# A change to a kernel

A Trainium2 kernel in Tile for eight cores. Each change is traced through the code before it is run; then its result is given, and at the end why.

## The inputs

From the reference program:

~~~python
kernel_name = 'mk_xattn_ffn_d1_seqx_r8_dc5aec'
~~~

The reference program's inputs, by name, type and shape, before any split over the cores:

~~~text
x: bfloat16 [8, 128, 256]
ctx_2048: bfloat16 [8, 128, 256]
mask_Bx1x2048_fk1: bfloat16 [8, 1, 256]
L0_xattn_Wq: bfloat16 [128, 128]
L0_xattn_bq: bfloat16 [128]
L0_xattn_Wk: bfloat16 [128, 128]
L0_xattn_bk: bfloat16 [128]
L0_xattn_Wv: bfloat16 [128, 128]
L0_xattn_bv: bfloat16 [128]
L0_ffn_w_gate: bfloat16 [1024, 256]
L0_ffn_w_up: bfloat16 [1024, 256]
L0_ffn_w_down: bfloat16 [256, 1024]
~~~

## The kernel

This version passes the check below.

~~~python
import numpy as np
from concourse import mybir
from concourse.libnrt import PhysicalAddress, get_dma_mask_from_physical, logical_to_physical_core_id
F32 = mybir.dt.float32
BF16 = mybir.dt.bfloat16
U16 = mybir.dt.uint16
ACT = mybir.ActivationFunctionType
OP = mybir.AluOpType
AX = mybir.AxisListType
ALL = ("core_a", "core_b", "hbm")
P = 128
def input_shard_spec():
    return {
        "x": (ALL, None, None),
        "ctx_2048": (ALL, None, None),
        "mask_Bx1x2048_fk1": (ALL, None, None),
        "L0_ffn_w_gate": (ALL, None),
        "L0_ffn_w_up": (ALL, None),
        "L0_ffn_w_down": (None, ALL),
    }
def _quant(nc, pool, src, K, B, frac_c, clip, outs, tagp):
    ee = pool.tile([P, K, B], BF16, name=tagp + "_ee")
    nc.vector.tensor_single_scalar(ee[:].bitcast(U16), src.bitcast(U16), 0x7F80, OP.bitwise_and)
    yield
    eb = pool.tile([P, B], BF16, name=tagp + "_eb")
    nc.vector.tensor_reduce(eb[:], ee[:].rearrange("p k b -> p b k"), axis=AX.X, op=OP.max)
    yield
    e2 = pool.tile([P, K, B], BF16, name=tagp + "_e2")
    nc.vector.tensor_scalar_mul(e2[:], ee[:], frac_c)
    yield
    cl = pool.tile([P, 3, B], BF16, name=tagp + "_cl")
    nc.vector.tensor_scalar_mul(cl[:, 0], eb[:], frac_c * 0.25)
    nc.vector.tensor_scalar_mul(cl[:, 1], eb[:], clip * 0.25)
    nc.vector.tensor_scalar_mul(cl[:, 2], eb[:], -clip * 0.25)
    yield
    def bc(i):
        return cl[:, i].unsqueeze(1).to_broadcast([P, K, B])
    nc.vector.tensor_tensor(e2[:], e2[:], bc(0), op=OP.max)
    yield
    t = pool.tile([P, K, B], BF16, name=tagp + "_t")
    nc.vector.tensor_tensor(t[:], src, e2[:], op=OP.add)
    yield
    nc.vector.tensor_tensor(t[:], t[:], e2[:], op=OP.subtract)
    yield
    nc.vector.tensor_tensor(t[:], t[:], bc(1), op=OP.min)
    yield
    for lo, C, out in outs:
        nc.vector.tensor_tensor(
            out.rearrange("p c k b -> p k c b"),
            t[:, :, 4 * lo : 4 * lo + 4 * C].rearrange("p k (c b) -> p k c b", b=4),
            cl[:, 2, 4 * lo : 4 * lo + 4 * C].rearrange("p (c b) -> p c b", b=4).unsqueeze(1).to_broadcast([P, K, C, 4]),
            op=OP.max,
        )
        yield
def kernel(tc, ins, outs):
    nc = tc.nc
    cst_np = np.zeros((P, P + 8), np.uint16)
    cst_np[:, 0:P] = np.eye(P, dtype=np.float32).view(np.uint32) >> 16
    mask_np = np.zeros((P, 4), np.float32)
    for c in range(P):
        mask_np[c, (c // 8) % 4] = 1.0
    cst_np[:, P:] = mask_np.view(np.uint16)
    cst_d = nc.inline_tensor(cst_np, name="cst")
    with (
        tc.sbuf_pool(name="sb", bufs=1) as sb,
        tc.sbuf_pool(name="pp", bufs=3) as pp,
        tc.psum_pool(name="ps1", bufs=1) as ps1,
        tc.manual_schedule(),
    ):
        _body(tc, nc, ins, outs[0], cst_d, sb, pp, ps1)
def _body(tc, nc, ins, out, cst_d, sb, pp, ps1):
    x = sb.tile([P, 256], BF16, name="x")
    cx = sb.tile([P, 256], BF16, name="cx")
    wqkv = sb.tile([P, 3, P], BF16, name="wqkv")
    cst = sb.tile([P, P + 8], U16, name="cst_sb")
    bqk = sb.tile([P, 2], BF16, name="bqk")
    bv = sb.tile([1, P], BF16, name="bv")
    wall = sb.tile([P, 24, 32], BF16, name="wall")
    every = sb.tile([P, 8, 4 * P], BF16, name="every")
    every2 = sb.tile([P, 8, 2 * P], BF16, name="every2")
    nc.sync.dma_start(out=x[:], in_=ins["x"][0])
    nc.scalar.dma_start(out=wqkv[:, 0], in_=ins["L0_xattn_Wq"][:, :])
    nc.gpsimd.dma_start(out=cst[:], in_=cst_d[:, :])
    nc.scalar.preload_act_table_set("natural_log_exp_and_others")
    nc.sync.dma_start(out=wqkv[:, 1], in_=ins["L0_xattn_Wk"][:, :])
    nc.scalar.dma_start(out=cx[:], in_=ins["ctx_2048"][0])
    nc.gpsimd.dma_start(out=bqk[:, 1:2], in_=ins["L0_xattn_bk"][:].unsqueeze(1))
    nc.gpsimd.dma_start(out=bqk[:, 0:1], in_=ins["L0_xattn_bq"][:].unsqueeze(1))
    nc.gpsimd.dma_start(out=bv[:], in_=ins["L0_xattn_bv"][:].unsqueeze(0))
    nc.sync.dma_start(out=wqkv[:, 2], in_=ins["L0_xattn_Wv"][:, :])
    nc.scalar.dma_start(out=wall[:, 8:16], in_=ins["L0_ffn_w_up"][:, :].rearrange("p (b k) -> p b k", k=32))
    nc.sync.dma_start(out=wall[:, 0:8], in_=ins["L0_ffn_w_gate"][:, :].rearrange("p (b k) -> p b k", k=32))
    nc.sync.dma_start(
        out=wall[:, 16:24].rearrange("p (h b) k -> p h (b k)", h=2),
        in_=ins["L0_ffn_w_down"][:, :].rearrange("(h p) i -> p h i", p=P),
    )
    with tc.collective(replica_groups=[list(range(8))], shared_outs=[every[:], every2[:]], sems=2) as cc:
        with (
            tc.psum_pool(name="ps", bufs=2) as ps,
            tc.psum_pool(name="pw", bufs=1) as pw,
            tc.psum_pool(name="pvp", bufs=2) as pvp,
        ):
            state = _front(tc, nc, cc, x, cx, wqkv, cst, bqk, bv, wall, every, every2, sb, pp, ps, pw, pvp, ps1)
    allo = sb.tile([P, 2, 8, P], BF16, name="allo")
    nc.gpsimd.memset(allo[:], 0.0)
    with tc.psum_pool(name="pf", bufs=1, reuse_waits="tile") as pf:
        fin = _ffn(tc, nc, state, x, every, every2, sb, pf, ps1)
    _gather(tc, nc, out, fin, allo)
def _front(tc, nc, cc, x, cx, wqkv, cst, bqk, bv, wall, every, every2, sb, pp, ps, pw, pvp, ps1):
    ident = cst[:, 0:P].bitcast(BF16)
    hmask = cst[:, P : P + 8].bitcast(F32)
    ones = sb.tile([1, P], BF16, name="ones")
    nc.vector.memset(ones[:], 1.0)
    epsb = sb.tile([P, 1], F32, name="epsb")
    nc.vector.memset(epsb[:], 1e-5)
    va = sb.tile([P, 2, 16, 9], BF16, name="va")
    nc.vector.memset(va[:], 1.0)
    st1 = sb.tile([P, 6], F32, name="st1")
    nc.vector.bn_stats(st1[:], x[:])
    mv = sb.tile([P, 2], F32, name="mv1")
    nc.vector.bn_aggr(mv[:], st1[:])
    rs = sb.tile([P, 1], F32, name="rs1")
    nc.scalar.activation(rs[:], mv[:, 1:2], ACT.Ln, bias=epsb[:])
    nc.scalar.activation(rs[:], rs[:], ACT.Exp, scale=-0.5)
    wT = sb.tile([P, 3, P], BF16, name="wT")
    wk_ps = pvp.tile([P, P], BF16, name="wk_ps", tag="pv")
    wq_ps = pw.tile([P, P], BF16, name="wq_ps", tag="w")
    nc.tensor.transpose(wq_ps[:], wqkv[:, 0], ident)
    nc.tensor.transpose(wk_ps[:], wqkv[:, 1], ident)
    nc.scalar.copy(wT[:, 0], wq_ps[:])
    nc.vector.tensor_copy(wT[:, 1], wk_ps[:])
    k_ps = ps1.tile([P, 256], F32, name="k_ps", tag="m")
    nc.tensor.matmul(k_ps[:], wT[:, 1], cx[:], start=True, stop=True)
    wv_ps = pvp.tile([P, P], BF16, name="wv_ps", tag="pv")
    nc.tensor.transpose(wv_ps[:], wqkv[:, 2], ident)
    nc.scalar.copy(wT[:, 2], wv_ps[:])
    xn = sb.tile([P, 256], BF16, name="xn")
    nc.vector.tensor_scalar(xn[:], x[:], mv[:, 0:1], rs[:], op0=OP.subtract, op1=OP.mult)
    q_ps = pvp.tile([P, 256], F32, name="q_ps", tag="pv")
    nc.tensor.matmul(q_ps[:], wT[:, 0], xn[:], start=True, stop=True)
    bqkf = sb.tile([P, 2], F32, name="bqkf")
    nc.vector.tensor_copy(bqkf[:, 1:2], bqk[:, 1:2])
    nc.gpsimd.tensor_copy(bqkf[:, 0:1], bqk[:, 0:1])
    km = sb.tile([P, 4, 256], BF16, name="km")
    q = sb.tile([P, 256], BF16, name="q")
    nc.scalar.activation(q[:], q_ps[:], ACT.Identity, bias=bqkf[:, 0:1])
    def kmask(g):
        nc.vector.scalar_tensor_tensor(
            km[:, g : g + 2],
            k_ps[:].unsqueeze(1).to_broadcast([P, 2, 256]),
            bqkf[:, 1:2],
            hmask[:, g : g + 2].unsqueeze(2).to_broadcast([P, 2, 256]),
            op0=OP.add,
            op1=OP.mult,
        )
    kmask(0)
    wp = sb.tile([P, 3, 32, 8], BF16, name="wp")
    for i in (1, 0, 2):
        nc.gpsimd.tensor_copy(wp[:, i], wall[:, 8 * i : 8 * i + 8].rearrange("p b k -> p k b"))
    wq = sb.tile([P, 6, 32, 4], BF16, name="wq")
    mine = sb.tile([P, 6, P], BF16, name="mine")
    gens = [_quant(nc, sb, wp[:, i], 32, 8, 96.0, 6.0, [(0, 2, wq[:, 2 * i : 2 * i + 2])], "wq%d" % i) for i in range(3)]
    def weights():
        for _ in gens[1]:
            yield
            next(gens[0])
            yield
    def weights_out():
        w_ps = pw.tile([P, 4, P], BF16, name="w_ps", tag="w")
        for c in range(4):
            nc.tensor.transpose(w_ps[:, c], wq[:, c].rearrange("p k b -> p (k b)"), ident)
        yield
        nc.scalar.copy(
            mine[:, 0:4].rearrange("p a (k b) -> p a b k", b=4), w_ps[:].rearrange("p a (b k) -> p a b k", k=32)
        )
        inc = cc.remote_dma_broadcast_einops(
            every[:], mine[:, 0:4].rearrange("p a b -> p (a b)"), remote_sem=cc.sems[0], repeat="R p f -> S p R f"
        )
        cc.wait_inc(cc.sems[0], inc, acquire=[every[:]])
        yield
    def weights_down():
        yield from gens[2]
        yield
        w_ps = pw.tile([P, 2, P], BF16, name="w_ps2", tag="w")
        for c in range(2):
            nc.tensor.transpose(w_ps[:, c], wq[:, 4 + c].rearrange("p k b -> p (k b)"), ident)
        nc.scalar.copy(mine[:, 4:6], w_ps[:])
        inc = cc.remote_dma_broadcast_einops(
            every2[:], mine[:, 4:6].rearrange("p a b -> p (a b)"), remote_sem=cc.sems[1], repeat="R p f -> S p R f"
        )
        cc.wait_inc(cc.sems[1], inc, acquire=[every2[:]])
        yield
    groups = [(tt, jp, gp) for tt in range(2) for jp in range(2) for gp in range(2)]
    pts = {}
    def scores(n):
        tt, jp, gp = groups[n]
        s_ps = ps.tile([P, 2, 2, 2, P], F32, name="s_ps", tag="big")
        for gg in range(2):
            for st in range(2):
                for i in range(2):
                    j = 2 * jp + i
                    nc.tensor.matmul(
                        s_ps[:, i, gg, st],
                        km[32 * j : 32 * j + 32, 2 * gp + gg, st * P : st * P + P],
                        q[32 * j : 32 * j + 32, tt * P : tt * P + P],
                        start=True,
                        stop=True,
                    )
        pt = pp.tile([P, 2, 2, 2, P], BF16, name="pt")
        nc.scalar.activation(pt[:], s_ps[:], ACT.Exp, scale=float(8**-0.5))
        pts[n] = pt
    scores(0)
    kmask(2)
    scores(1)
    v_ps = pw.tile([P, 2, P], F32, name="v_ps", tag="w")
    nc.tensor.matmul(v_ps[:], ones[:], bv[:].unsqueeze(1).to_broadcast([1, 2, P]), start=True, stop=False)
    for st in range(2):
        nc.tensor.matmul(v_ps[:, st], cx[:, st * P : st * P + P], wT[:, 2], start=False, stop=(st == 1))
    bg, bgo, bgd = weights(), weights_out(), weights_down()
    def work(g, k):
        for _ in range(k):
            next(g, None)
    work(bg, 6)
    nc.vector.tensor_copy(va[:, :, :, 0:8], v_ps[:].rearrange("p s (h d) -> p s h d", d=8))
    x2 = ps1.tile([P, 256], F32, name="x2", tag="m")
    rec = sb.tile([P, 2, 16, 1], F32, name="rec")
    oT = sb.tile([P, 2, P], BF16, name="oT")
    st2 = sb.tile([P, 2, 6], F32, name="st2")
    def normalize(tt, jp, gp, pvv):
        hs = slice(2 * gp, 2 * gp + 2)
        rv = rec[:, tt].rearrange("p (j g) d -> p j g d", g=4)[:, 2 * jp : 2 * jp + 2, hs]
        nc.vector.reciprocal(rv, pvv[:, :, :, 8:9])
        nc.vector.tensor_tensor(
            oT[:, tt].rearrange("p (j g d) -> p j g d", g=4, d=8)[:, 2 * jp : 2 * jp + 2, hs],
            pvv[:, :, :, 0:8],
            rv.to_broadcast([P, 2, 2, 8]),
            op=OP.mult,
        )
    for n in range(8):
        tt, jp, gp = groups[n]
        if n + 2 < 8:
            scores(n + 2)
        if n == 5:
            work(bgo, 1)
        pv = pvp.tile([P, 2, 2, 9], F32, name="pv", tag="pv")
        for i in range(2):
            for gg in range(2):
                h = 4 * (2 * jp + i) + 2 * gp + gg
                for st in range(2):
                    nc.tensor.matmul(pv[:, i, gg], pts[n][:, i, gg, st], va[:, st, h], start=(st == 0), stop=(st == 1))
        normalize(tt, jp, gp, pv)
        if n == 5 or n == 7:
            tt = n // 7
            nc.tensor.matmul(x2[:, tt * P : tt * P + P], ident, x[:, tt * P : tt * P + P], start=True, stop=False)
            nc.tensor.matmul(x2[:, tt * P : tt * P + P], oT[:, tt], ident, start=False, stop=True)
            nc.vector.bn_stats(st2[:, tt], x2[:, tt * P : tt * P + P])
        work(bg, (4, 4, 4, 0, 0, 0, 0, 0)[n])
        work(bgd, (0, 0, 0, 3, 2, 1, 0, 0)[n])
    work(bgo, 1)
    mv2 = sb.tile([P, 2], F32, name="mv2")
    nc.vector.bn_aggr(mv2[:], st2[:].rearrange("p a b -> p (a b)"))
    work(bgd, 3)
    rs2 = sb.tile([P, 1], F32, name="rs2")
    nc.scalar.activation(rs2[:], mv2[:, 1:2], ACT.Ln, bias=epsb[:])
    nc.scalar.activation(rs2[:], rs2[:], ACT.Exp, scale=-0.5)
    work(bgd, 2)
    nc.scalar.preload_act_table(ACT.Silu)
    y = sb.tile([P, 32, 8], BF16, name="y")
    nc.vector.tensor_scalar(
        y[:].rearrange("p k b -> p b k"),
        x2[:].rearrange("p (b k) -> p b k", k=32),
        mv2[:, 0:1],
        rs2[:],
        op0=OP.subtract,
        op1=OP.mult,
    )
    return ident, oT, y, wp
def _act_quant(nc, pool, src, K, B, e2_engine, c_out, x_outs, tagp):
    ee = pool.tile([P, K, B], BF16, name=tagp + "_ee")
    nc.vector.tensor_single_scalar(ee[:].bitcast(U16), src.bitcast(U16), 0x7F80, OP.bitwise_and)
    yield
    eb = pool.tile([P, B], BF16, name=tagp + "_eb")
    nc.vector.tensor_reduce(eb[:], ee[:].rearrange("p k b -> p b k"), axis=AX.X, op=OP.max)
    yield
    e2 = pool.tile([P, K, B], BF16, name=tagp + "_e2")
    if e2_engine is nc.scalar:
        nc.scalar.mul(e2[:], ee[:], 24.0)
    else:
        nc.vector.tensor_scalar_mul(e2[:], ee[:], 24.0)
    cl = pool.tile([P, 3, B], BF16, name=tagp + "_cl")
    nc.vector.tensor_scalar_mul(cl[:, 0], eb[:], 1.875)
    nc.vector.tensor_scalar_mul(cl[:, 1], eb[:], 6.0)
    nc.vector.tensor_scalar_mul(cl[:, 2], eb[:], -1.875)
    yield
    C = B // 4
    def chunked(ap, lo, n):
        return ap[:, :, 4 * lo : 4 * lo + 4 * n].rearrange("p k (c b) -> p k c b", b=4)
    def bc(i, lo, n):
        v = cl[:, i, 4 * lo : 4 * lo + 4 * n].rearrange("p (c b) -> p c b", b=4)
        return v.unsqueeze(1).to_broadcast([P, K, n, 4])
    nc.vector.tensor_tensor(c_out.rearrange("p c k b -> p k c b"), chunked(e2[:], 0, C), bc(1, 0, C), op=OP.max)
    yield
    t = pool.tile([P, K, B], BF16, name=tagp + "_t")
    nc.vector.tensor_tensor(t[:], src, cl[:, 0].unsqueeze(1).to_broadcast([P, K, B]), op=OP.min)
    yield
    for lo, n, out in x_outs:
        nc.vector.tensor_tensor(out.rearrange("p c k b -> p k c b"), chunked(t[:], lo, n), bc(2, lo, n), op=OP.max)
        yield
def _ffn(tc, nc, state, x, every, every2, sb, pf, ps1):
    ident, oT, y, wp = state
    def flat(ap):
        return ap.rearrange("p k b -> p (k b)")
    gu_ps = [[pf.tile([P, 512], F32, name="%s_ps%d" % (nm, hf), tag="%s%d" % (nm, hf)) for nm in "gu"] for hf in range(2)]
    def keep_warm(n):
        for _ in range(n):
            nc.tensor.matmul(gu_ps[1][1][:], ident, wp[:, 0:2].rearrange("p a k b -> p (a k b)"), start=True, stop=True)
    def turn_c(c, ps, lo, n):
        for i in range(lo, lo + n):
            nc.tensor.transpose(ps[:, i], flat(c[:, i]), ident)
    def turn_t(c, xq, ps, lo, n):
        for i in range(lo, lo + n):
            nc.tensor.matmul(ps[:, i], flat(c[:, i]), ident, start=True, stop=False)
            nc.tensor.matmul(ps[:, i], flat(xq[:, i]), ident, start=False, stop=True)
    d_ps = [(pf, ps1)[tt].tile([P, P], F32, name="d_ps%d" % tt, tag=("d", "m")[tt]) for tt in range(2)]
    keep_warm(8)
    yc = sb.tile([P, 2, 32, 4], BF16, name="yc")
    yx = sb.tile([P, 2, 32, 4], BF16, name="yx")
    for _ in _act_quant(nc, sb, y[:], 32, 8, nc.vector, yc[:], [(0, 2, yx[:])], "yq"):
        pass
    yc_ps = pf.tile([P, 2, P], BF16, name="yc_ps", tag="A")
    yt_ps = pf.tile([P, 2, P], F32, name="yt_ps", tag="B")
    ycT = sb.tile([P, 2, P], BF16, name="ycT")
    ytT = sb.tile([P, 2, P], BF16, name="ytT")
    turn_c(yc, yc_ps, 0, 2)
    nc.scalar.mul(ycT[:], yc_ps[:], -1.0)
    def gate_up(hf, aT, first, last):
        for i in range(2):
            for j in range(2):
                lo = 256 * i + P * j
                nc.tensor.matmul(
                    gu_ps[hf][i][:],
                    aT[:, j],
                    every[:, 4 * hf : 4 * hf + 4, lo : lo + P].rearrange("p r (k b) -> p k r b", b=4),
                    start=(first and j == 0),
                    stop=(last and j == 1),
                )
    gate_up(0, ycT, True, False)
    turn_t(yc, yx, yt_ps, 0, 2)
    nc.vector.tensor_copy(ytT[:], yt_ps[:])
    gate_up(0, ytT, False, True)
    gate_up(1, ycT, True, False)
    gate_up(1, ytT, False, True)
    for tt in range(2):
        nc.tensor.matmul(d_ps[tt][:], ident, x[:, tt * P : tt * P + P], start=True, stop=False)
        nc.tensor.matmul(d_ps[tt][:], oT[:, tt], ident, start=False, stop=False)
    sg = [sb.tile([P, 32, 16], BF16, name="sg%d" % hf) for hf in range(2)]
    us = sb.tile([P, 32, 16], BF16, name="us")
    h = [sb.tile([P, 32, 16], BF16, name="h%d" % hf) for hf in range(2)]
    hc = [sb.tile([P, 4, 32, 4], BF16, name="hc%d" % hf) for hf in range(2)]
    hx = [sb.tile([P, 4, 32, 4], BF16, name="hx%d" % hf) for hf in range(2)]
    hcT = [sb.tile([P, 4, P], BF16, name="hcT%d" % hf) for hf in range(2)]
    htT = [sb.tile([P, 4, P], BF16, name="htT%d" % hf) for hf in range(2)]
    for hf in range(2):
        nc.scalar.activation(flat(sg[hf][:]), gu_ps[hf][0][:], ACT.Silu)
    nc.scalar.copy(flat(us[:]), gu_ps[1][1][:])
    def steps(hf, outs):
        u = gu_ps[0][1][:].rearrange("p (k b) -> p k b", b=16) if hf == 0 else us[:]
        nc.vector.tensor_tensor(h[hf][:], sg[hf][:], u, op=OP.mult)
        yield
        yield from _act_quant(nc, sb, h[hf][:], 32, 16, nc.scalar, hc[hf][:], outs, "hq%d" % hf)
    def down(aT, hf, lo, n, last=False):
        for ch in range(2):
            for i in range(lo, lo + n):
                nc.tensor.matmul(
                    d_ps[ch][:],
                    aT[hf][:, i],
                    every2[:, 4 * hf + i, P * ch : P * ch + P],
                    start=False,
                    stop=(last and i == 3),
                )
    g0 = steps(0, [(0, 4, hx[0][:])])
    g1 = steps(1, [(0, 2, hx[1][:, 0:2]), (2, 2, hx[1][:, 2:4])])
    c_ps = [pf.tile([P, 4, P], BF16, name="c_ps%d" % hf, tag=("A", "g0")[hf]) for hf in range(2)]
    t_ps = [pf.tile([P, 4, P], F32, name="t_ps%d" % hf, tag=("B", "u0")[hf]) for hf in range(2)]
    for k in range(3):
        next(g0)
    next(g1)
    next(g0)
    next(g1)
    next(g0)
    next(g1)
    turn_c(hc[0], c_ps[0], 0, 4)
    nc.scalar.mul(hcT[0][:], c_ps[0][:], -1.0)
    for _ in g0:
        next(g1)
    turn_t(hc[0], hx[0], t_ps[0], 0, 4)
    down(hcT, 0, 0, 4)
    nc.scalar.copy(htT[0][:], t_ps[0][:])
    turn_c(hc[1], c_ps[1], 0, 4)
    down(htT, 0, 0, 4)
    nc.scalar.mul(hcT[1][:], c_ps[1][:], -1.0)
    for _ in g1:
        pass
    down(hcT, 1, 0, 4)
    turn_t(hc[1], hx[1], t_ps[1], 0, 2)
    nc.scalar.copy(htT[1][:, 0:2], t_ps[1][:, 0:2])
    turn_t(hc[1], hx[1], t_ps[1], 2, 2)
    nc.vector.tensor_copy(htT[1][:, 2:4], t_ps[1][:, 2:4])
    down(htT, 1, 0, 2)
    down(htT, 1, 2, 2, last=True)
    fin = [sb.tile([P, P], BF16, name="fin%d" % ch) for ch in range(2)]
    nc.vector.tensor_copy(fin[0][:], d_ps[0][:])
    nc.scalar.copy(fin[1][:], d_ps[1][:])
    return fin
def _gather(tc, nc, out, fin, allo):
    with tc.collective(replica_groups=[list(range(8))], shared_outs=[allo[:]], sems=2) as cc:
        for arm in tc.SwitchCoreId([mybir.EngineType.Pool], n=512):
            rank = arm.logical % 8
            node = arm.node_id_4
            phys = [logical_to_physical_core_id(arm.logical - rank + r, node) for r in range(8)]
            masks = [get_dma_mask_from_physical(p, phys[0]) for p in phys]
            to = PhysicalAddress.from_phys(phys[0], node_id=node)
            for ch in range(2):
                cc.remote_dma(
                    allo[:, ch, rank],
                    fin[ch][:],
                    remote_sem=cc.sems[ch],
                    pid=to.pnc,
                    routing_id=arm.pa.rid,
                    dma_engine_mask=masks[rank],
                )
            if rank == 0:
                for ch in range(2):
                    cc.wait_inc(cc.sems[ch], sum(bin(m).count("1") for m in masks), acquire=[allo[:, ch]])
    for ch, eng in ((0, nc.sync), (1, nc.scalar)):
        eng.dma_start(out=out[:, :, P * ch : P * ch + P].rearrange("r p f -> p r f"), in_=allo[:, ch])
~~~

## The check

Each version is built for the chip and then run in the instruction-level simulator with its race detector on. The run must end, and the outputs must be finite and agree with the reference within bounds. A version can fail by a data race, a semaphore race, a deadlock, NaN or inf, wrong values, a read of memory that it has not written, or a refusal by the build. The simulator fills memory that was never written with NaN and refuses most reads of bytes that still belong to an earlier tile. Tile gives a tile its slot at its first write; tiles of one tag take their slots in the order in which the code first writes them, while other ready work may be reordered; a deadlock over slots is found when the kernel is built.

## Change 1, to the kernel above

~~~diff
--- before.py
+++ after.py
@@ -101,10 +101,10 @@
             tc.psum_pool(name="pvp", bufs=2) as pvp,
         ):
             state = _front(tc, nc, cc, x, cx, wqkv, cst, bqk, bv, wall, every, every2, sb, pp, ps, pw, pvp, ps1)
-    allo = sb.tile([P, 2, 8, P], BF16, name="allo")
-    nc.gpsimd.memset(allo[:], 0.0)
-    with tc.psum_pool(name="pf", bufs=1, reuse_waits="tile") as pf:
-        fin = _ffn(tc, nc, state, x, every, every2, sb, pf, ps1)
+        allo = sb.tile([P, 8, 256], BF16, name="allo")
+        nc.gpsimd.memset(allo[:], 0.0)
+        with tc.psum_pool(name="pf", bufs=1, reuse_waits="tile") as pf:
+            fin = _ffn(tc, nc, state, x, every, every2, sb, pf, ps1)
     _gather(tc, nc, out, fin, allo)
 def _front(tc, nc, cc, x, cx, wqkv, cst, bqk, bv, wall, every, every2, sb, pp, ps, pw, pvp, ps1):
     ident = cst[:, 0:P].bitcast(BF16)
@@ -180,8 +180,8 @@
         yield
     def weights_down():
         yield from gens[2]
-        yield
-        w_ps = pw.tile([P, 2, P], BF16, name="w_ps2", tag="w")
+    def weights_down_out(pf):
+        w_ps = pf.tile([P, 2, P], BF16, name="w_ps2", tag="d")
         for c in range(2):
             nc.tensor.transpose(w_ps[:, c], wq[:, 4 + c].rearrange("p k b -> p (k b)"), ident)
         nc.scalar.copy(mine[:, 4:6], w_ps[:])
@@ -189,7 +189,6 @@
             every2[:], mine[:, 4:6].rearrange("p a b -> p (a b)"), remote_sem=cc.sems[1], repeat="R p f -> S p R f"
         )
         cc.wait_inc(cc.sems[1], inc, acquire=[every2[:]])
-        yield
     groups = [(tt, jp, gp) for tt in range(2) for jp in range(2) for gp in range(2)]
     pts = {}
     def scores(n):
@@ -255,15 +254,14 @@
             nc.tensor.matmul(x2[:, tt * P : tt * P + P], oT[:, tt], ident, start=False, stop=True)
             nc.vector.bn_stats(st2[:, tt], x2[:, tt * P : tt * P + P])
         work(bg, (4, 4, 4, 0, 0, 0, 0, 0)[n])
-        work(bgd, (0, 0, 0, 3, 2, 1, 0, 0)[n])
+        work(bgd, (0, 0, 0, 3, 2, 0, 0, 0)[n])
     work(bgo, 1)
     mv2 = sb.tile([P, 2], F32, name="mv2")
     nc.vector.bn_aggr(mv2[:], st2[:].rearrange("p a b -> p (a b)"))
-    work(bgd, 3)
+    work(bgd, 2)
     rs2 = sb.tile([P, 1], F32, name="rs2")
     nc.scalar.activation(rs2[:], mv2[:, 1:2], ACT.Ln, bias=epsb[:])
     nc.scalar.activation(rs2[:], rs2[:], ACT.Exp, scale=-0.5)
-    work(bgd, 2)
     nc.scalar.preload_act_table(ACT.Silu)
     y = sb.tile([P, 32, 8], BF16, name="y")
     nc.vector.tensor_scalar(
@@ -274,7 +272,7 @@
         op0=OP.subtract,
         op1=OP.mult,
     )
-    return ident, oT, y, wp
+    return ident, oT, y, wp, lambda k: work(bgd, k), weights_down_out
 def _act_quant(nc, pool, src, K, B, e2_engine, c_out, x_outs, tagp):
     ee = pool.tile([P, K, B], BF16, name=tagp + "_ee")
     nc.vector.tensor_single_scalar(ee[:].bitcast(U16), src.bitcast(U16), 0x7F80, OP.bitwise_and)
@@ -307,7 +305,7 @@
         nc.vector.tensor_tensor(out.rearrange("p c k b -> p k c b"), chunked(t[:], lo, n), bc(2, lo, n), op=OP.max)
         yield
 def _ffn(tc, nc, state, x, every, every2, sb, pf, ps1):
-    ident, oT, y, wp = state
+    ident, oT, y, wp, work_down, weights_down_out = state
     def flat(ap):
         return ap.rearrange("p k b -> p (k b)")
     gu_ps = [[pf.tile([P, 512], F32, name="%s_ps%d" % (nm, hf), tag="%s%d" % (nm, hf)) for nm in "gu"] for hf in range(2)]
@@ -321,7 +319,6 @@
         for i in range(lo, lo + n):
             nc.tensor.matmul(ps[:, i], flat(c[:, i]), ident, start=True, stop=False)
             nc.tensor.matmul(ps[:, i], flat(xq[:, i]), ident, start=False, stop=True)
-    d_ps = [(pf, ps1)[tt].tile([P, P], F32, name="d_ps%d" % tt, tag=("d", "m")[tt]) for tt in range(2)]
     keep_warm(8)
     yc = sb.tile([P, 2, 32, 4], BF16, name="yc")
     yx = sb.tile([P, 2, 32, 4], BF16, name="yx")
@@ -344,12 +341,15 @@
                     start=(first and j == 0),
                     stop=(last and j == 1),
                 )
-    gate_up(0, ycT, True, False)
     turn_t(yc, yx, yt_ps, 0, 2)
     nc.vector.tensor_copy(ytT[:], yt_ps[:])
+    work_down(100)
+    gate_up(0, ycT, True, False)
     gate_up(0, ytT, False, True)
+    weights_down_out(pf)
     gate_up(1, ycT, True, False)
     gate_up(1, ytT, False, True)
+    d_ps = [(pf, ps1)[tt].tile([P, P], F32, name="d_ps%d" % tt, tag=("d", "m")[tt]) for tt in range(2)]
     for tt in range(2):
         nc.tensor.matmul(d_ps[tt][:], ident, x[:, tt * P : tt * P + P], start=True, stop=False)
         nc.tensor.matmul(d_ps[tt][:], oT[:, tt], ident, start=False, stop=False)
@@ -360,9 +360,6 @@
     hx = [sb.tile([P, 4, 32, 4], BF16, name="hx%d" % hf) for hf in range(2)]
     hcT = [sb.tile([P, 4, P], BF16, name="hcT%d" % hf) for hf in range(2)]
     htT = [sb.tile([P, 4, P], BF16, name="htT%d" % hf) for hf in range(2)]
-    for hf in range(2):
-        nc.scalar.activation(flat(sg[hf][:]), gu_ps[hf][0][:], ACT.Silu)
-    nc.scalar.copy(flat(us[:]), gu_ps[1][1][:])
     def steps(hf, outs):
         u = gu_ps[0][1][:].rearrange("p (k b) -> p k b", b=16) if hf == 0 else us[:]
         nc.vector.tensor_tensor(h[hf][:], sg[hf][:], u, op=OP.mult)
@@ -378,27 +375,29 @@
                     start=False,
                     stop=(last and i == 3),
                 )
+    nc.scalar.activation(flat(sg[0][:]), gu_ps[0][0][:], ACT.Silu)
+    nc.scalar.activation(flat(sg[1][:]), gu_ps[1][0][:], ACT.Silu)
     g0 = steps(0, [(0, 4, hx[0][:])])
     g1 = steps(1, [(0, 2, hx[1][:, 0:2]), (2, 2, hx[1][:, 2:4])])
     c_ps = [pf.tile([P, 4, P], BF16, name="c_ps%d" % hf, tag=("A", "g0")[hf]) for hf in range(2)]
     t_ps = [pf.tile([P, 4, P], F32, name="t_ps%d" % hf, tag=("B", "u0")[hf]) for hf in range(2)]
-    for k in range(3):
+    for _ in range(6):
         next(g0)
+    turn_c(hc[0], c_ps[0], 0, 4)
+    nc.scalar.copy(flat(us[:]), gu_ps[1][1][:])
     next(g1)
     next(g0)
     next(g1)
-    next(g0)
-    next(g1)
-    turn_c(hc[0], c_ps[0], 0, 4)
     nc.scalar.mul(hcT[0][:], c_ps[0][:], -1.0)
-    for _ in g0:
-        next(g1)
     turn_t(hc[0], hx[0], t_ps[0], 0, 4)
     down(hcT, 0, 0, 4)
     nc.scalar.copy(htT[0][:], t_ps[0][:])
     turn_c(hc[1], c_ps[1], 0, 4)
     down(htT, 0, 0, 4)
     nc.scalar.mul(hcT[1][:], c_ps[1][:], -1.0)
+    next(g1)
+    next(g1)
+    next(g1)
     for _ in g1:
         pass
     down(hcT, 1, 0, 4)
@@ -408,9 +407,9 @@
     nc.vector.tensor_copy(htT[1][:, 2:4], t_ps[1][:, 2:4])
     down(htT, 1, 0, 2)
     down(htT, 1, 2, 2, last=True)
-    fin = [sb.tile([P, P], BF16, name="fin%d" % ch) for ch in range(2)]
-    nc.vector.tensor_copy(fin[0][:], d_ps[0][:])
-    nc.scalar.copy(fin[1][:], d_ps[1][:])
+    fin = sb.tile([P, 256], BF16, name="fin")
+    nc.vector.tensor_copy(fin[:, 0:P], d_ps[0][:])
+    nc.scalar.copy(fin[:, P:256], d_ps[1][:])
     return fin
 def _gather(tc, nc, out, fin, allo):
     with tc.collective(replica_groups=[list(range(8))], shared_outs=[allo[:]], sems=2) as cc:
@@ -422,8 +421,8 @@
             to = PhysicalAddress.from_phys(phys[0], node_id=node)
             for ch in range(2):
                 cc.remote_dma(
-                    allo[:, ch, rank],
-                    fin[ch][:],
+                    allo[64 * ch : 64 * ch + 64, rank],
+                    fin[64 * ch : 64 * ch + 64],
                     remote_sem=cc.sems[ch],
                     pid=to.pnc,
                     routing_id=arm.pa.rid,
@@ -431,6 +430,9 @@
                 )
             if rank == 0:
                 for ch in range(2):
-                    cc.wait_inc(cc.sems[ch], sum(bin(m).count("1") for m in masks), acquire=[allo[:, ch]])
+                    cc.wait_inc(
+                        cc.sems[ch], sum(bin(m).count("1") for m in masks), acquire=[allo[64 * ch : 64 * ch + 64]]
+                    )
     for ch, eng in ((0, nc.sync), (1, nc.scalar)):
-        eng.dma_start(out=out[:, :, P * ch : P * ch + P].rearrange("r p f -> p r f"), in_=allo[:, ch])
+        ps = slice(64 * ch, 64 * ch + 64)
+        eng.dma_start(out=out[:, ps].rearrange("r p f -> p r f"), in_=allo[ps])
~~~

### Trace

1. The hunks in order.
 - Hunk 1: `allo` becomes `[P, 8, 256]`; its memset, pool `pf` and `_ffn` move inside the first `tc.collective`.
 - Hunks 2–3: `weights_down` keeps only `yield from gens[2]`. `weights_down_out(pf)` takes `w_ps2` from `pf`, tag `"d"`, and holds the `every2` broadcast and `cc.wait_inc(cc.sems[1], ...)`.
 - Hunk 4: the `bgd` counts become 3, 2, then 2 after `bn_aggr`; the later `work(bgd, 2)` goes.
 - Hunks 5–6: the state tuple carries two closures.
 - Hunks 7–8: `d_ps` creation moves down; `gate_up(0, ycT, ...)` moves after the `ytT` copy; `work_down(100)` and `weights_down_out(pf)` are inserted.
 - Hunks 9–10: the Silu calls and the `us` copy move; the interleave of `g0` and `g1` is rewritten.
 - Hunk 11: `fin` becomes one `[P, 256]` tile.
 - Hunks 12–13: the gather splits by partition halves instead of column halves.

2. Collective scope. Does `cc` still live when `weights_down_out` uses `cc.sems[1]`? `_ffn` is now called at the indentation of the `with tc.collective(...) as cc` body, so it does. Pools `ps`, `pw` and `pvp` close before `pf` opens, as their inner `with` ends after `_front`. `_gather` opens its own collective after the first has closed. The memset of `allo` is traced before that, so the zero fill precedes the remote writes in dependency order. This closes.

3. `bgd` count. `_quant` with one output yields after `ee`, `eb`, `e2`, `cl`, max, add, subtract, min and the output: nine yields. The trips give 3 at `n == 3`, 2 at `n == 4` and 2 after `bn_aggr`, which makes 7 and ends at the subtract. `work_down(100)` runs min and the write of `wq[:, 4:6]`; `next(g, None)` absorbs the remaining calls. `weights_down_out` comes afterwards and reads `wq[:, 4 + c]`, already written. `mine[:, 4:6]` is written by `nc.scalar.copy` before the broadcast reads it. `every2` is first read in `down`, after the traced `wait_inc`. This closes.

4. PSUM slots. Tags in `pf` are `g0`, `u0`, `g1`, `u1`, `d`, `A` and `B`, one buffer each and each at most 2 KiB: seven banks. With `m` in `ps1` that makes eight, the limit the Trainium skill's PSUM page gives. `w_ps2` is the first writer of `d`, its only reader is the ScalarE copy, and `d_ps[0]` is first written afterwards. Could that cycle? On PE the order is `w_ps2` transposes, `gate_up(1)`, then the `d_ps` matmul, which waits for the copy; the copy needs only the transposes ahead of it. There is no cycle. `d_ps[1]` follows `x2` on `m`, whose last reader is the `y` instruction in `_front`. The transposes keep matching dtypes, BF16 into a BF16 tile.

5. `gate_up(0, ...)`. The `ycT` pass has `start=True` at `j == 0`, and the `ytT` pass ends with `stop=True`; the order start then stop is kept with nothing else in those banks between. `ycT` is written by `nc.scalar.mul` well before. The warm-up writes of `gu_ps[1][1]` are overwritten by the `start=True` of `gate_up(1, ycT, True, False)`. This closes.

6. Silu and `us`. `sg[0]` and `sg[1]` are written before `g0` starts. `us` is written by `nc.scalar.copy(flat(us[:]), gu_ps[1][1][:])` before the first `next(g1)`, and `g1` is the only reader of `us`. `c_ps[1]` on `g0` follows the Silu read of `gu_ps[0][0]`; `t_ps[1]` on `u0` follows the first step of `generator g0`, which reads `gu_ps[0][1]`. This closes.

7. The generators `g0` and `g1`, counted step by step. `steps` yields after `h` (1). `_act_quant` then yields after `ee` (2), `eb` (3), `e2` and `cl` (4), the write of `c_out` (5) and `t` (6). After that comes one yield per entry of `x_outs`: step 7 for `g0`, steps 7 and 8 for `g1`. So `hc[hf]` is written only in step 5.
 - `for _ in range(6): next(g0)` runs steps 1–6, so `hc[0]` is written and `turn_c(hc[0], ...)` is sound.
 - `next(g1)` runs step 1: `h[1]`.
 - `next(g0)` runs step 7: `hx[0]`, in time for `turn_t(hc[0], hx[0], ...)`.
 - `next(g1)` runs step 2: `ee` of half 1.
 - Then come `hcT[0]`, `turn_t`, `down(hcT, 0, 0, 4)` and the `htT[0]` copy.
 - Then `turn_c(hc[1], c_ps[1], 0, 4)`.

8. Has anything written `hc[1]` by that line? `g1` stands at step 2. The old loop `for _ in g0: next(g1)`, with three earlier `next(g1)` calls, brought `g1` to step 5 before `turn_c(hc[1], ...)`: three plus two trips. The change removes that loop and one `next(g1)`. The three replacement calls stand after `nc.scalar.mul(hcT[1][:], c_ps[1][:], -1.0)`, and these are steps 3, 4 and 5. The write `nc.vector.tensor_tensor(c_out.rearrange(...), ...)` of `hc[1]` is therefore traced after its own reader.

9. Could some other line supply those bytes, or could reordering help? `hc[1]` is `sb.tile([P, 4, 32, 4], BF16, name="hc1")`, a name of its own with no memset and no other writer. Dependencies come from access history in traced order, so `turn_c` has no producer to wait for, and the later write is at most a write-after-read behind it. Moving the write ahead of the read would break that order. Tile gives a slot at the first write, so at the transpose `hc[1]` does not even own written bytes: it holds NaN in the simulator, or another tile's bytes. The read is of unwritten memory on every schedule. If it were let through, `hcT[1]` would carry those bytes into `down(hcT, 1, 0, 4)` and both `d_ps` tiles.

10. The rest of the tail. The remaining `for _ in g1` runs steps 6–8, so `hx[1]` is ready for `turn_t(hc[1], hx[1], ...)`, and by then `hc[1]` is written. Only `turn_c` is too early.

11. The gather. `fin[64*ch : 64*ch+64]` is 64 × 256, matching `allo[64*ch : 64*ch+64, rank]`. `out[:, ps]` rearranged is 64 × 8 × 256, matching `allo[ps]`. Each `wait_inc` acquires the half that its semaphore covers. Both column halves of `fin` are written before either send reads its rows, and the partition halves are disjoint. `allo` and `fin` keep their total bytes. This closes.

12. Weighing. The pools, semaphores, scope and gather hold in the printed lines. One fault stands and depends on no timing: `turn_c(hc[1], c_ps[1], 0, 4)` is traced with `g1` at step 2, while `hc[1]` is first written at step 5. A NaN or a wrong value would only be the consequence of that read, so the forecast is that the check stops first at a read of a tile never written.

Verdict before the run: it reads memory that it has not written, or goes out of bounds (chance of passing: 3 in 100).

### Result

The version produced NaN or inf.

~~~text
concourse.bass_interp.WorkerFailure: Worker process crashed during simulation: 1 (exit code 1), 2 (exit code 1), 5 (exit code 1), 8 (exit code 1)
Worker 1 raised bass_rust.NonfiniteError: c_ps1_529 has 65536 nan elements, 100%
(The other workers' errors are in this exception's `raised`, and on stderr.)
~~~

## Trying a fix

Steps 8 and 9 found it: `c_ps1_529` is the target of `turn_c(hc[1], c_ps[1], 0, 4)`, and 65536 is 128 × 4 × 128, the whole tile. The repair must run steps 3 to 5 of `g1` before that line; moving the three calls suffices.

~~~diff
--- before.py
+++ after.py
@@ -393,10 +393,10 @@
     down(hcT, 0, 0, 4)
     nc.scalar.copy(htT[0][:], t_ps[0][:])
+    next(g1)
+    next(g1)
+    next(g1)
     turn_c(hc[1], c_ps[1], 0, 4)
     down(htT, 0, 0, 4)
     nc.scalar.mul(hcT[1][:], c_ps[1][:], -1.0)
-    next(g1)
-    next(g1)
-    next(g1)
     for _ in g1:
         pass
~~~

With the two calls already made, `g1` reaches step 5 and all of `hc[1]` is written before its transpose. The final loop still runs steps 6 to 8. The moved `nc.scalar.mul` of step 4 needs only earlier work, so no wait cycle arises, and no tile is added. The remaining risk is a fault that the NaN hid, chiefly in the partition-split gather or the wider scope of the first collective; both appear sound. Chance of passing: 88 in 100.

The patched version passed the check.

The run confirms the repair for the check; it was not run on a chip. The patch cures the fault: `turn_c(hc[1], ...)` again waits for step 5 of `g1`. On TensorE `down(htT, 0, 0, 4)` stands behind those transposes, as it did before change 1. The gather and wider scope passed only as part of the whole.

## Why change 1 failed

The deciding rule is Tile's: dependencies follow the traced order of the accesses, so a reader traced before its only writer gets no producer to wait for. Before the change, three `next(g1)` calls and two trips of `for _ in g0: next(g1)` stood ahead of `turn_c(hc[1], ...)` and protected it.

On a chip the stale bytes would pass through `hcT[1]` and `down(hcT, 1, 0, 4)` into both `d_ps` tiles and give wrong outputs, so harm is real there (not run).

The trace in hindsight. Steps 7 and 8 decided it, and both hold on a recount. Step 12 found the fault, but its forecast of the kind is false: the check let the read of unwritten bytes through and stopped at the NaN in the transposes' output, which step 12 had called only a consequence. Step 9 had named NaN as the fill.

The failing run stopped there, so it says nothing of the gather. The pass of the patched version, whose only difference is the place of three `next(g1)` calls, settles for the check the doubts closed in steps 3, 4 and 11: the `bgd` count, the `d` slot and the partition halves. No step named a second fault, and none showed.

To carry over. When a change reorders `next` calls on generators that emit instructions, count the calls before each consumer and compare with the step that writes the bytes it reads.
